# A change to a kernel

A Trainium2 kernel in raw Bass. Each change is traced through the code before it is run; then its result is given, and at the end why.

## The inputs

From the reference program:

~~~python
kernel_name = 'mk_vit_tower_d2_tok_img1024_r4_329e6b'
~~~

The reference program's inputs, by name, type and shape:

~~~text
x: float32 [32, 3, 96, 96]
L0_tok_ln1_g: float32 [768]
L0_tok_ln1_b: float32 [768]
L0_tok_W_proj: float32 [768, 256]
L0_tok_b_proj: float32 [256]
L0_tok_ln2_g: float32 [256]
L0_tok_ln2_b: float32 [256]
L0_tok_cls_token: float32 [1, 1, 256]
L0_tok_pos_emb: float32 [1, 37, 256]
L0_attn_W_Q: float32 [256, 256]
L0_attn_W_K: float32 [256, 256]
L0_attn_W_V: float32 [256, 256]
L0_attn_W_O: float32 [256, 256]
L0_attn_q_ln_w: float32 [16]
L0_attn_q_ln_b: float32 [16]
L0_attn_k_ln_w: float32 [16]
L0_attn_k_ln_b: float32 [16]
L0_attn_sparse_W_V: float32 [16, 16, 128]
L0_attn_sparse_W_O: float32 [16, 128, 16]
L0_ffn_gate_w: float32 [256, 8]
L0_ffn_w1: float32 [8, 256, 1024]
L0_ffn_b1: float32 [8, 1024]
L0_ffn_w2: float32 [8, 1024, 256]
L0_ffn_b2: float32 [8, 256]
L1_attn_W_DQ: float32 [256, 32]
L1_attn_b_DQ: float32 [32]
L1_attn_W_UQ: float32 [32, 1024]
L1_attn_b_UQ: float32 [1024]
L1_attn_W_DKV: float32 [256, 32]
L1_attn_b_DKV: float32 [32]
L1_attn_W_UK: float32 [32, 1024]
L1_attn_b_UK: float32 [1024]
L1_attn_W_UV: float32 [32, 1024]
L1_attn_b_UV: float32 [1024]
L1_attn_W_QR: float32 [32, 256]
L1_attn_b_QR: float32 [256]
L1_attn_W_KR: float32 [256, 32]
L1_attn_b_KR: float32 [32]
L1_attn_W_O: float32 [1024, 256]
L1_attn_b_O: float32 [256]
L1_ffn_router_w: float32 [16, 256]
L1_ffn_gate_up_proj: float32 [16, 256, 512]
L1_ffn_down_proj: float32 [16, 256, 256]
L1_ffn_shared_gate_w: float32 [1024, 256]
L1_ffn_shared_up_w: float32 [1024, 256]
L1_ffn_shared_down_w: float32 [256, 1024]
~~~

## The kernel

This version passes the check below. Parts that the changes do not touch are left out, as marked.

~~~python
import concourse.bass as bass
from concourse import mybir
from contextlib import ExitStack
F32 = mybir.dt.float32
BF16 = mybir.dt.bfloat16
I32 = mybir.dt.int32
U32 = mybir.dt.uint32
ALU = mybir.AluOpType
ACT = mybir.ActivationFunctionType
AX = mybir.AxisListType
P = 128
B, C, HW, PS = 32, 3, 96, 16
G = HW // PS
ED = 256
KC = ED // P
PD = C * PS * PS
PC = PD // P
NP = G * G
S = NP + 1
TOK = B * S
NT = 10
# ... lines 22 to 26 left out
E0, FF0, NT0 = 8, 1024, 17
H1, DK, DC = 8, 128, 32
E1, FF1, NT1, SF = 16, 256, 25, 1024
assert NT0 == (TOK + E0 * (P - 1)) // P and NT1 == (TOK + E1 * (P - 1)) // P
BLOCKS = [(0, 512), (512, 512), (1024, TOK - 1024)]
# ... lines 32 to 37 left out
    def did(self, ins):
        ins.then_inc(self.sem, 1)
        self.n += 1
    def wait(self):
        self.engine.wait_ge(self.sem, self.base + self.n)
def pipelined(engine, n, *stages):
    longest = max(delay for _, delay in stages)
    def step(at, r=None):
        for f, delay in stages:
            i = at - delay
            if r is not None:
                f(r * 2 + i, i % 2, r + i // 2)
            elif 0 <= i < n:
                f(i, i % 2, i // 2)
    first = (longest + 3) // 2
    for at in range(2 * first):
        step(at)
    with engine.Fori(first, n // 2) as r:
        step(0, r)
        step(1, r)
    for at in range(2 * (n // 2), n + longest):
        step(at)
def vit_tower(nc, a, out):
    ctx = ExitStack()
    with ctx:
        def sb(name, shape, dt=F32):
# ... lines 64 to 72 left out
        xn = sb("xn", [P, NT, ED])
        xT = sb("xT", [P, KC, NT * P])
        ident = sb("ident", [P, P])
# ... lines 76 to 79 left out
        before = sb("before", [P, P], BF16)
# ... lines 81 to 84 left out
        eps_col = sb("eps_col", [P, 1])
        stats = sb("stats", [P, NT, 3, 6])
        meanvar = sb("meanvar", [P, NT, 2])
        sd = sb("sd", [P, NT])
# ... lines 89 to 104 left out
        tile_e = sb("tile_e", [1, 2, NT1], I32)
        onehot_f = sb("onehot_f", [P, NT, E0])
        gate_w0 = sb("gate_w0", [P, KC, E0])
        router1 = sb("router1", [E1, ED])
        routerT1 = sb("routerT1", [P, KC, E1])
# ... lines 110 to 121 left out
        keyT = sb("keyT", [P, H1 // 2, P])
        valO = sb("valO", [P, 2, ED])
        bias_o = sb("bias_o", [P, ED])
        KB = 256
        R1, R2, R3, RE = 0, 64 * KB, 96 * KB, 156 * KB
        arena = sb("arena", [P, RE])
        arena_ap = arena[:, :]
        class Area:
            def __init__(self, start, end):
                self.next, self.end = start, end
            def take(self, *shape):
                n = 1
                for x in shape:
                    n *= x
                v = arena_ap[:, self.next:self.next + n]
                self.next += n
                assert self.next <= self.end, (self.next, self.end)
                if len(shape) == 1:
                    return v
                names = "abcd"[:len(shape)]
                return v.rearrange(f"p ({' '.join(names)}) -> p {' '.join(names)}",
                                   **{c: s for c, s in zip(names, shape)})
        w1 = arena_ap[:, R1:R1 + E0 * KC * FF0]
        w2 = arena_ap[:, R2:R2 + E0 * FF0 // P * ED]
        gate_up = arena_ap[:, R1:R1 + E1 * KC * 2 * FF1]
        down = arena_ap[:, R2:R2 + E1 * FF1 // P * ED]
        wx = Area(R2 - 8 * KB, R2)
        qT, kT, vT, woe = (wx.take(KC, ED) for _ in range(4))
# ... lines 150 to 164 left out
        woT = emb.take(KC, ED)
# ... lines 166 to 170 left out
        patch = emb1.take(2, PD)
        patchT = emb1.take(2, PC, P)
        w_proj = emb1.take(PC, ED)
        wg_proj = emb1.take(PC, ED)
# ... lines 175 to 185 left out
        yT = qn.rearrange("p c b n -> p c (b n)")
        p_ring = at0.take(2, 16, QP)
# ... lines 188 to 200 stand in the diff
        keys = at1.take(H1 // 2, B * S)
        ctx1T = at1.take(2, NT * P)
        lat_v = at1.take(2, 2, 2 * DC)
        u_ring = at1.take(2, 2, 2 * QP)
        lk_ring = at1.take(2, 2 * QP)
        p1_ring = at1.take(2, 8, QP)
# ... lines 207 to 222 stand in the diff
        x = a["x"]
# ... lines 224 to 287 left out
        def arrived(engine, name, n=None):
            engine.wait_ge(load_sem[name], 16 * (len(loads[name]) if n is None else n))
        (prep_zeroed, consts_ready, averages_ready, prep_mm, prep_out, tiled_ready, folded, ln1_stats, ln1_sd,
# ... lines 291 to 299 left out
         w_mm, w_ready, shg_mm, shu_mm, silu_ready, sT_ready, sho_mm, sho_taken, stored, xscaled) = [sem(n) for n in """
# ... lines 301 to 311 left out
        rows_loaded = [[sem(f"rows_loaded{l}{s}") for s in range(2)] for l in range(2)]
# ... lines 313 to 315 left out
        hid_ready = [sem(f"hid_ready{l}") for l in range(2)]
# ... lines 317 to 319 left out
        y_ready = [sem(f"y_ready{l}") for l in range(2)]
        y_stored = [[sem(f"y_stored{l}{s}") for s in range(2)] for l in range(2)]
        experts_done = sem("experts_done")
        spread, reshuffled, tile_order = sem("spread"), sem("reshuffled"), sem("tile_order")
        def to_tiles(c):
# ... lines 325 to 329 left out
            late_y = y[:, 1 + 4 * G:1 + 6 * G, :].rearrange("p (r w u) b -> p w u r b", r=2, w=2)
            for w in range(2):
                yield late_o[:, w], late_y[:, w]
            yield o[:, S - 1, :], y[:, 0, :]
# ... lines 334 to 348 stand in the diff
        @block.sync
        def _(sp):
            def load(name, part=slice(None)):
                with nc.allow_non_contiguous_dma(reason="columns of a few vectors"):
                    for dst, src in loads[name][part]:
                        sp.dma_start(dst, src).then_inc(load_sem[name], 16)
# ... lines 355 to 365 stand in the diff
                for n in range(0, nt_of[l], 8):
                    m = min(8, nt_of[l] - n)
                    sp.dma_start(zx[:, n:n + m, :], zero[:, 0:m * ED].rearrange("p (n e) -> p n e", e=ED))\
                      .then_inc(zero_stored, 16)
            sp.wait_ge(zero_stored, 16 * 7)
            sp.wait_ge(embedded, 1)
            load("w1", slice(0, E0 - 1))
            sp.wait_ge(qk_norm, len(QK))
            load("w2", slice(0, E0 // 2))
            sp.wait_ge(c_taken, PAIRS)
# ... lines 376 to 379 left out
            sp.wait_ge(spread, 16 * H0)
# ... lines 381 to 384 left out
            sp.wait_ge(o_mm, NT)
            load("w1", slice(E0 - 1, E0))
            load("w2", slice(E0 // 2, E0))
            def experts(l):
# ... lines 389 to 415 stand in the diff
        def _(pool):
# ... lines 417 to 488 left out
            def scatter(l):
                pool.wait_ge(slots_ready, l + 1)
                pool.wait_ge(zero_stored, 16 * 7)
                for t in range(NT):
                    n = P if t < NT - 1 else B
                    pool.indirect_dma_start(
                        out=sorted_x[l], out_offset=bass.IndirectOffsetOnAxis(
                            ap=slot[0:n, l, t:t + 1].bitcast(U32), axis=0),
                        in_=xn[0:n, t, :], in_offset=None).then_inc(scattered, 16)
            def store_rows(l):
# ... lines 499 to 505 stand in the diff
                    pool.wait_ge(y_stored[l][s], 16 * ((nt_of[l] + 1 - s) // 2))
# ... lines 507 to 516 left out
            pool.wait_ge(y_mm[0], NT0 + 1)
# ... lines 518 to 541 left out
        def _(act):
            def evacuated(sems, dst, src, **kw):
# ... lines 544 to 547 left out
            def ln1_deviation(n, t0, t1):
# ... lines 549 to 581 stand in the diff
                    evacuated(prep_out, two(dst), src)
                elif what == "router":
                    evacuated(prep_out, two(routerT1[:]), src[:, 0:KC * E1])
# ... lines 585 to 591 left out
                elif what == "keyT":
                    evacuated(prep_out, keyT[:].rearrange("p a (r n) -> p (a r) n", r=2)[:, :, 0:DC + 1],
                              src[:, 0:H1 * (DC + 1)].rearrange("p (g n) -> p g n", g=H1))
                elif what == "valO":
# ... lines 596 to 601 stand in the diff
                act.wait_ge(var_mm, v + 1)
                act.activation(sq[:, v % QKR, 0:n], bank(QKR + v % QKR)[:, 0:n], ACT.Sqrt, bias=eps_col[:, 0:1])\
                   .then_inc(sd_ready, 1)
            def key_affine(v):
                _, c, blk = QK[v]
                c0, n = BLOCKS[blk]
                act.wait_ge(qk_norm, v + 1)
                part = kn[:, c].rearrange("p b n -> p n b")[:, c0 // B:(c0 + n) // B, :]
                act.activation(part, part, ACT.Identity, scale=k_w[:, 0:1], bias=k_b[:, 0:1]).then_inc(khead_ready, 1)
            for v, (_, _, blk) in enumerate(QK):
# ... lines 612 to 615 left out
                act.activation(raw[:, v % QKR, 0:n], bank(v % QKR)[:, 0:n], ACT.Copy).then_inc(sq_ready, 1)
# ... lines 617 to 626 left out
            def queries(i, s, k):
                act.wait_ge(s_mm, i)
                for half in range(2):
                    r = slice(64 * half, 64 * half + 64)
                    act.activation(q_ring[r, s, :, :, QP * half:QP * half + S],
                                   qn[r, :, bass.ds(i * 2, 2), :], ACT.Identity,
                                   scale=q_w[r, 0:1], bias=q_b[r, 0:1]).then_inc(q_ready, 1)
            def values(i, s, k):
                act.wait_ge(v_mm, i + 2)
                act.wait_ge(c_mm, i)
                for half in range(2):
                    for j in range(2):
                        cols = lambda v: v.rearrange("p (g two d) -> p g two d", two=2, d=HD0)[:, :, half, :]
                        act.activation(cols(v_ring[64 * half:64 * half + 64, s, j, :]),
                                       cols(bank(6)[64 * j:64 * j + 64, 0:ED]), ACT.Copy).then_inc(v_ready, 1)
# ... lines 642 to 652 left out
            for dst, src in to_tiles(0):
                act.activation(dst, src, ACT.Copy).then_inc(tile_order, 1)
            layernorm(1)
            act.wait_ge(top_ready, 1)
            act.activation(logits[:, :, 0:E0], logits[:, :, 0:E0], ACT.Exp).then_inc(gate_ready, 1)
            for n in range(3):
                act.wait_ge(ohT_mm, n + 1)
                m = min(4, NT - 4 * n)
                act.activation(onehotT[0:E0, 4 * n:4 * n + m, :].rearrange("p t n -> p (t n)"),
                               bank(5 + n)[0:E0, 0:P * m], ACT.Copy).then_inc(ohT_ready, 1)
# ... lines 663 to 669 stand in the diff
                act.wait_ge(hidT_mm[0], i + 2)
# ... lines 671 to 677 stand in the diff
            act.wait_ge(at1_zeroed, 1)
            v = 0
            for which in range(2):
                for c0, n in BLOCKS:
# ... lines 682 to 686 left out
                    act.activation(dst, bank(v % 2)[:, 0:n].rearrange("p (n b) -> p n b", b=B), ACT.Identity,
                                   bias=(bias_k if which else bias_u)[:, 0:1]).then_inc(lat_ready, 1)
                    v += 1
            for v in range(12):
                c0, n = BLOCKS[v % 3]
                act.wait_ge(keys_mm, v + 1)
                act.activation(keys[:, v // 3, c0:c0 + n], bank(2 + v % 2)[:, 0:n], ACT.Copy).then_inc(keys_ready, 1)
            def queries1(i, s, k):
                act.wait_ge(s1_mm, i)
                for half in range(2):
                    r = slice(64 * half, 64 * half + 64)
                    act.activation(u_ring[r, s, :, QP * half:QP * half + QP],
                                   lat_u[r, bass.ds(i * 2, 2), :], ACT.Copy).then_inc(u_ready, 1)
            def values1(i, s, k):
                act.wait_ge(lv_mm, i + 2)
                act.wait_ge(c1_mm, i)
                for half in range(2):
                    for j in range(2):
                        act.activation(lat_v[64 * half:64 * half + 64, s, j, DC * half:DC * half + DC],
                                       bank(6)[64 * j:64 * j + 64, 0:DC], ACT.Copy).then_inc(lv_ready, 1)
# ... lines 707 to 719 left out
            for v in range(12):
                act.wait_ge(w_mm, v + 1)
                if v < 8:
                    dst = (gT if v < 4 else upT)[:, v % 4 // 2, 512 * (v % 2):512 * (v % 2) + 512]
# ... lines 724 to 750 stand in the diff
            def wide(v, n):
                return v.rearrange("p (g o) -> p g o", o=1).broadcast_to((v.shape[0], v.shape[1], n))
# ... lines 753 to 757 left out
            blk = block16[:, :, :].rearrange("p j i -> p (j i)")
            ch.did(dve.tensor_scalar(average[:], blk, 1.0 / HD0, None, ALU.mult))
            ch.wait()
            dve.tensor_tensor(out=centre[:], in0=ident[:], in1=average[:], op=ALU.subtract).then_inc(averages_ready, 1)
# ... lines 762 to 776 left out
            last.then_inc(folded, 1)
# ... lines 778 to 780 left out
            def norm1(t):
                if t >= 2:
                    dve.wait_ge(patch_mm, t - 1)
# ... lines 784 to 808 left out
            last.then_inc(ln2_stats, 1)
# ... lines 810 to 816 left out
            dve.wait_ge(ln2_sd, 1)
# ... lines 818 to 823 left out
            dve.wait_ge(prep_mm, 1 + PREP.index("mix") + 1)
            dve.scalar_tensor_tensor(out=blockM, in0=bank(7 - PREP.index("mix") % 2)[:, 0:P], scalar=1.0 / (P * P),
                                     in1=blk, op0=ALU.mult, op1=ALU.mult).then_inc(mixed, 1)
# ... lines 827 to 835 left out
            arrived(dve, "small")
# ... lines 837 to 843 stand in the diff
                        ch.did(dve.bn_stats(stats[:, t, 0, :], h[:, t, :]))
                    ch.wait()
# ... lines 846 to 852 stand in the diff
                        dve.tensor_scalar(xn[:, t, :], h[:, t, :], meanvar[:, t, 0:1], rstd[:, t:t + 1],
                                          ALU.subtract, ALU.mult).then_inc(xn_ready, 1)
            layernorm(0)
            for v, (which, c, bl) in enumerate(QK):
                c0, n = BLOCKS[bl]
# ... lines 858 to 909 left out
            def add_heads(made, taken):
                def bring(t0, t1):
# ... lines 912 to 916 left out
                    dve.wait_ge(o_taken, taken + t1)
                return bring
            dve.wait_ge(reshuffled, 16 * H0)
            for dst, src in to_tiles(1):
                dve.tensor_copy(dst, src).then_inc(tile_order, 1)
            layernorm(1, add_heads(o_mm, 0))
            def route(l):
# ... lines 924 to 930 stand in the diff
                if l:
                    dve.sem_inc(top_ready, 1)
                ch.did(dve.tensor_tensor(out=mk, in0=lg, in1=wide(top[:], E), op=ALU.is_equal))
                ch.wait()
                if l == 0:
                    dve.tensor_tensor(out=lg, in0=lg, in1=wide(top[:], E), op=ALU.subtract).then_inc(top_ready, 1)
# ... lines 937 to 986 left out
                dve.sem_inc(slots_ready, 1)
            route(0)
            def take_hid0(i, s, k):
# ... lines 990 to 1001 stand in the diff
                return dve.scalar_tensor_tensor(out=h[:, t, :], in0=src, scalar=weight[:, t:t + 1],
# ... lines 1003 to 1041 left out
                dve.reciprocal(sm1[:, s, :], sm1[:, s, :]).then_inc(p1_sum, 1)
            pipelined(dve, PAIRS, (fmax1, 0), (fctx1, 2), (fsum1, 0))
# ... lines 1044 to 1078 stand in the diff
                for n, (l, r) in enumerate(terms):
                    last = pe.matmul(dst, l, r, start=n == 0, stop=n == len(terms) - 1)
                return last
            for ahead in (v_mm, s_mm, c_mm, t_mm, lv_mm, s1_mm, c1_mm, t1_mm, *rows_mm, *hidT_mm, *y_mm):
                pe.sem_inc(ahead, 1)
            pe.wait_ge(consts_ready, 1)
            pe.wait_ge(prep_zeroed, 1)
# ... lines 1086 to 1115 stand in the diff
                    pe.wait_ge(prep_out, prep_done(n - 2))
                b = bank(7 - n % 2)
                if what in ("q", "k"):
# ... lines 1119 to 1148 left out
                elif what == "valO":
                    for hd in range(H1):
                        r, half = 32 * (hd // 2), hd % 2
# ... lines 1152 to 1159 left out
                elif what == "woe":
                    pe.wait_ge(mixed, 1)
# ... lines 1162 to 1176 stand in the diff
                if v < len(QK):
                    which, c, bl = QK[v]
                    c0, n = BLOCKS[bl]
# ... lines 1180 to 1193 left out
            def scores0(i, s, k):
                pe.wait_ge(xv_ready, i * 2 + 2)
                pe.wait_ge(v_ready, i * 4)
                product(bank(6)[:, 0:ED], [(xv[:, s, c, :], vT[:, c, :]) for c in range(KC)]).then_inc(v_mm, 1)
# ... lines 1198 to 1227 left out
            def heads_out(tokens, w, done, before_):
                for t in range(NT):
                    m = P if t < NT - 1 else B
                    if t >= 4:
                        pe.wait_ge(o_taken, before_ + t - 3)
                    product(bank(4 + t % 4)[0:m, 0:ED], [(tokens(c, t), w[:, c, :]) for c in range(2)])\
# ... lines 1234 to 1247 stand in the diff
                pe.matmul(rank, before[:], oh, start=True, stop=False)
# ... lines 1249 to 1254 left out
            pe.wait_ge(slots_ready, 1)
            for n in range(3):
                m = min(4, NT - 4 * n)
                for t in range(4 * n, 4 * n + m):
                    last = turned(bank(5 + n)[0:E0, P * (t - 4 * n):P * (t - 4 * n) + P], onehot_f[:, t, :])
                last.then_inc(ohT_mm, 1)
# ... lines 1261 to 1294 stand in the diff
                pe.matmul(bank(4 + t % 4)[:, 0:ED], onehotT[0:E0, t, :], b2[:], start=True, stop=True).then_inc(bias2_mm, 1)
            layernorm(2)
# ... lines 1297 to 1305 left out
            for v in range(12):
                c0, n = BLOCKS[v % 3]
# ... lines 1308 to 1312 left out
            def scores1(i, s, k):
                pe.wait_ge(lk_ready, i + 1)
                pe.wait_ge(lv_ready, i * 4)
                turned(bank(6)[:, 0:P], lk_ring[:, s, :]).then_inc(lv_mm, 1)
# ... lines 1317 to 1329 left out
            def context1(i, s, k):
# ... lines 1331 to 1333 left out
                for g in range(4):
                    j, half = g // 2, g % 2
# ... lines 1336 to 1338 left out
                last.then_inc(c1_mm, 1)
# ... lines 1340 to 1365 stand in the diff
                        .then_inc(shg_mm, 1)
                    if v >= 2:
# ... lines 1368 to 1403 stand in the diff
    from concourse.bass_utils import run_bass_kernel_spmd as run
# ... lines 1405 to 1414 left out
~~~

## The check

Each version is built for the chip and then run in the instruction-level simulator with its race detector on. The run must end, and the outputs must be finite and agree with the reference within bounds. A version can fail by a data race, a semaphore race, a deadlock, NaN or inf, wrong values, a read of memory that it has not written, or a refusal by the build. The simulator fills memory that was never written with NaN and refuses most reads of bytes that still belong to an earlier tile.

## Change 1, to the kernel above

~~~diff
--- before.py
+++ after.py
@@ -188,13 +188,12 @@
         pT = [at0.take(16, S) for _ in range(2)]
         mx = at0.take(2, 16)
         sm = at0.take(2, 16)
+        def rings(area, width, chunks):
+            return (area.take(2, ED), area.take(2, KC, P), area.take(2, width), area.take(2, chunks, P),
+                    area.take(2, ED))
         moe = Area(R3 + 32 * KB, RE)
         onehotT = moe.take(NT, P)
-        rows_in = moe.take(2, ED)
-        rowsT = moe.take(2, KC, P)
-        hid = moe.take(2, FF0)
-        hidT = moe.take(2, FF0 // P, P)
-        rows_out = moe.take(2, ED)
+        experts0 = rings(moe, FF0, FF0 // P)
         at1 = Area(R3, RE)
         lat_u = at1.take(B, QP)
         lat_k = at1.take(B * S)
@@ -207,16 +206,18 @@
         pT1 = [at1.take(4, 2, S) for _ in range(2)]
         mx1 = at1.take(2, 8)
         sm1 = at1.take(2, 8)
-        sh = Area(R3, R3 + 24 * KB)
+        sh = Area(R3, RE)
         gT = sh.take(KC, SF)
         upT = sh.take(KC, SF)
         dT = sh.take(SF // P, ED)
-        sh2 = Area(R3 + 24 * KB, RE)
-        sT = sh2.take(SF // P, 512)
-        sg = sh2.take(2, 512)
-        g_raw = sh2.take(SF // P, ED)
-        up_raw = sh2.take(SF // P, ED)
-        d_raw = Area(R3 + 24 * KB, RE).take(KC, SF)
+        sT = sh.take(SF // P, 512)
+        sg = sh.take(2, 512)
+        experts1 = rings(sh, 2 * FF1, FF1 // P)
+        sh_raw = Area(R2, R3)
+        g_raw = sh_raw.take(SF // P, ED)
+        up_raw = sh_raw.take(SF // P, ED)
+        d_raw = sh_raw.take(KC, SF)
+        rows_in, rowsT, hid, hidT, rows_out = zip(experts0, experts1)
         psum = ctx.enter_context(nc.psum_tensor("psum", [P, 8 * 512], F32))
         def bank(b, n=1):
             return psum[:, 512 * b:512 * (b + n)]
@@ -334,15 +335,16 @@
         gathered = [sem(f"gathered{t}") for t in range(NT)]
         silu1, mixed = sem("silu1"), sem("mixed")
         QK = [(which, c, n) for which in range(2) for c in range(KC) for n in range(len(BLOCKS))]
-        SH = [(n, f) for n in range(len(BLOCKS)) for f in range(SF // P)]
         SCALE0, SCALE1 = HD0 ** -0.5, (DK + DC) ** -0.5
-        PREP = ["q", "k", "v", "mix", "woT", "uk0", "uk1", "uq", "woe", "uv", "keyT", "router", "b1", "valO",
+        PREP = ["q", "k", "v", "woT", "uk0", "uk1", "uq", "uv", "keyT", "mix", "router", "woe", "b1", "valO",
                 "bias_o"]
+        PREP_AT = 5
         MIX = PREP.index("mix")
         def prep_done(n):
             return 1 + n + 1 - (n >= MIX)
         NCUT = 9
-        HALVES = [(0, 5), (5, NT)]
+        def halves(n):
+            return [(0, 5), (5, NT)] if n else [(0, NT)]
         e_of = [E0, E1]
         nt_of = [NT0, NT1]
         block = ctx.enter_context(nc.Block())
@@ -355,11 +357,11 @@
             load("x_a")
             load("proj")
             load("x_b")
+            load("attn0")
             sp.wait_ge(prep_zeroed, 1)
+            load("attn1")
             load("pos")
             load("cls")
-            load("attn0")
-            load("attn1")
             load("small")
             for l in range(2):
                 zx = sorted_x[l].rearrange("(n p) e -> p n e", p=P)
@@ -389,27 +391,26 @@
                 xs = sorted_x[l].rearrange("(t p) e -> p t e", p=P)
                 def front(i, s, k):
                     sp.wait_ge(rows_mm[l], i)
-                    sp.dma_start(rows_in[:, s:s + 1, :], xs[:, bass.ds(i, 1), :]).then_inc(rows_loaded[l][s], 16)
+                    sp.dma_start(rows_in[l][:, s:s + 1, :], xs[:, bass.ds(i, 1), :]).then_inc(rows_loaded[l][s], 16)
                 sp.wait_ge(scattered, 16 * NT * (l + 1))
                 pipelined(sp, nt_of[l], (front, 0))
             experts(0)
             sp.wait_ge(y_mm[0], NT0 + 1)
             for t in range(NT):
                 sp.wait_ge(gathered[t], 16)
+            load("shared")
             load("gate_up")
+            sp.wait_ge(w_mm, 12)
             load("down")
-            sp.wait_ge(o1_mm, NT)
-            load("shared", slice(0, 2))
-            load("shared", slice(2, 3))
-            sp.wait_ge(sho_mm, NT)
             experts(1)
             n = 0
             for t, nt, j, tok in token_runs():
                 if j == 0:
-                    sp.wait_ge(experts_done, t + nt)
+                    sp.wait_ge(experts_done, NT)
+                    sp.wait_ge(sho_taken, t + nt)
                 sp.dma_start(out[:, tok:tok + nt, :], h[32 * j:32 * j + 32, t:t + nt, :]).then_inc(stored, 16)
                 n += 1
-            sp.wait_ge(experts_done, NT)
+            sp.wait_ge(sho_taken, NT)
             sp.dma_start(out[:, 0, :], h[0:32, NT - 1, :]).then_inc(stored, 16)
             sp.wait_ge(stored, 16 * (n + 1))
         @block.gpsimd
@@ -499,7 +500,7 @@
                 ys = sorted_y[l].rearrange("(t p) e -> p t e", p=P)
                 def store(i, s, k):
                     pool.wait_ge(y_ready[l], i + 1)
-                    pool.dma_start(ys[:, bass.ds(i, 1), :], rows_out[:, s:s + 1, :]).then_inc(y_stored[l][s], 16)
+                    pool.dma_start(ys[:, bass.ds(i, 1), :], rows_out[l][:, s:s + 1, :]).then_inc(y_stored[l][s], 16)
                 pipelined(pool, nt_of[l], (store, 0))
             def gather(l):
                 for s in range(2):
@@ -549,33 +550,12 @@
                 act.wait_ge(ln1_stats, n + 1)
                 act.activation(sd[:, t0:t1], meanvar[:, t0:t1, 1], ACT.Sqrt, bias=eps_col[:, 0:1])\
                    .then_inc(ln1_sd, 1)
-            ln1_deviation(0, 0, G)
-            for t in range(NCUT):
-                act.wait_ge(patch_mm, t + 1)
-                if t >= 2:
-                    act.wait_ge(z_mm, t - 1)
-                act.activation(patchT[:, t % 2].rearrange("p c n -> p (c n)"),
-                               bank(2 * (t % 2), 2)[:, 0:PD], ACT.Copy).then_inc(patchT_ready, 1)
-                if t == G - 1:
-                    ln1_deviation(1, G, NCUT)
-            act.wait_ge(ln2_stats, 1)
-            act.activation(sd[:, 0:NCUT], meanvar[:, 0:NCUT, 1], ACT.Sqrt, bias=eps_col[:, 0:1]).then_inc(ln2_sd, 1)
-            def layernorm(n):
-                for half, (t0, t1) in enumerate(HALVES):
-                    act.wait_ge(ln_stats, 2 * n + half + 1)
-                    act.activation(sd[:, t0:t1], meanvar[:, t0:t1, 1], ACT.Sqrt, bias=eps_col[:, 0:1])\
-                       .then_inc(ln_sd, 1)
-                    for t in range(t0, t1):
-                        act.wait_ge(xT_mm, NT * n + t + 1)
-                        act.activation(xT[:, :, P * t:P * t + P],
-                                       bank(t % 4)[:, 0:KC * P].rearrange("p (k n) -> p k n", k=KC),
-                                       ACT.Copy).then_inc(xT_ready, 1)
-            pb = lambda n: bank(7 - n % 2)
-            for n, what in enumerate(PREP):
+            def prep_out_of_psum(n):
+                what = PREP[n]
                 if what == "mix":
-                    continue
+                    return
                 act.wait_ge(prep_mm, n + 2)
-                src = pb(n)
+                src = bank(7 - n % 2)
                 two = lambda v: v.rearrange("p k e -> p (k e)")
                 if what in ("q", "k", "v", "woT", "woe"):
                     dst = {"q": qT, "k": kT, "v": vT, "woT": woT, "woe": woe}[what]
@@ -596,6 +576,32 @@
                     evacuated(prep_out, two(valO[:]), src)
                 elif what == "bias_o":
                     evacuated(prep_out, bias_o[:], src[:, 0:ED])
+            ln1_deviation(0, 0, G)
+            for t in range(NCUT):
+                act.wait_ge(patch_mm, t + 1)
+                if t >= 2:
+                    act.wait_ge(z_mm, t - 1)
+                act.activation(patchT[:, t % 2].rearrange("p c n -> p (c n)"),
+                               bank(2 * (t % 2), 2)[:, 0:PD], ACT.Copy).then_inc(patchT_ready, 1)
+                if t == G - 1:
+                    ln1_deviation(1, G, NCUT)
+                if t >= PREP_AT:
+                    for n in range(2 * (t - PREP_AT), 2 * (t - PREP_AT) + 2):
+                        prep_out_of_psum(n)
+            act.wait_ge(ln2_stats, 1)
+            act.activation(sd[:, 0:NCUT], meanvar[:, 0:NCUT, 1], ACT.Sqrt, bias=eps_col[:, 0:1]).then_inc(ln2_sd, 1)
+            def layernorm(n):
+                for half, (t0, t1) in enumerate(halves(n)):
+                    act.wait_ge(ln_stats, 2 * n + half + (n == 0))
+                    act.activation(sd[:, t0:t1], meanvar[:, t0:t1, 1], ACT.Sqrt, bias=eps_col[:, 0:1])\
+                       .then_inc(ln_sd, 1)
+                    for t in range(t0, t1):
+                        act.wait_ge(xT_mm, NT * n + t + 1)
+                        act.activation(xT[:, :, P * t:P * t + P],
+                                       bank(t % 3)[:, 0:KC * P].rearrange("p (k n) -> p k n", k=KC),
+                                       ACT.Copy).then_inc(xT_ready, 1)
+            for n in range(2 * (NCUT - PREP_AT), len(PREP)):
+                prep_out_of_psum(n)
             layernorm(0)
             def sd_of(v):
                 n = BLOCKS[QK[v][2]][1]
@@ -663,7 +669,7 @@
             act.wait_ge(slots_ready, 1)
             def xfront(i, s, k):
                 act.wait_ge(rows_mm[0], i + 2)
-                act.activation(rowsT[:, s], bank(0)[:, 0:KC * P].rearrange("p (k n) -> p k n", k=KC), ACT.Copy)\
+                act.activation(rowsT[0][:, s], bank(0)[:, 0:KC * P].rearrange("p (k n) -> p k n", k=KC), ACT.Copy)\
                    .then_inc(rowsT_ready[0], 1)
             def xback(i, s, k):
                 e = act.value_load(tile_e[0:1, 0, bass.ds(i, 1)], min_val=0, max_val=E0 - 1)
@@ -671,7 +677,7 @@
                 act.wait_ge(y_mm[0], i)
                 b1f = b1T[:, :, :].rearrange("p e c -> p (e c)")
                 for c in range(FF0 // P):
-                    act.activation(hidT[:, s, c, :], bank(4, 2)[:, P * c:P * c + P], ACT.Gelu,
+                    act.activation(hidT[0][:, s, c, :], bank(4, 2)[:, P * c:P * c + P], ACT.Gelu,
                                    bias=b1f[:, bass.ds(e * (FF0 // P) + c, 1)]).then_inc(hidT_ready[0], 1)
             pipelined(act, NT0, (xfront, 0), (xback, 2))
             layernorm(2)
@@ -724,27 +730,30 @@
                 else:
                     dst = dT[:, 2 * (v - 8):2 * (v - 8) + 2, :].rearrange("p c e -> p (c e)")
                 act.activation(dst, bank(v % 2), ACT.Copy).then_inc(w_ready, 1)
-            for v, (blk, f) in enumerate(SH):
-                n = BLOCKS[blk][1]
-                act.wait_ge(shg_mm, v + 1)
-                if v >= 2:
-                    act.wait_ge(sT_ready, v - 1)
-                act.activation(sg[:, v % 2, 0:n], bank(v % 2)[:, 0:n], ACT.Silu).then_inc(silu_ready, 1)
-            act.wait_ge(slots_ready, 2)
+            def silus(bl):
+                n = BLOCKS[bl][1]
+                for v in range(bl * (SF // P), (bl + 1) * (SF // P)):
+                    act.wait_ge(shg_mm, v + 1)
+                    if v >= 2:
+                        act.wait_ge(sT_ready, v - 1)
+                    act.activation(sg[:, v % 2, 0:n], bank(v % 2)[:, 0:n], ACT.Silu).then_inc(silu_ready, 1)
+            silus(0)
             def xfront1(i, s, k):
                 act.wait_ge(rows_mm[1], i + 2)
-                act.activation(rowsT[:, s], bank(0)[:, 0:KC * P].rearrange("p (k n) -> p k n", k=KC), ACT.Copy)\
+                act.activation(rowsT[1][:, s], bank(0)[:, 0:KC * P].rearrange("p (k n) -> p k n", k=KC), ACT.Copy)\
                    .then_inc(rowsT_ready[1], 1)
             def xsilu1(i, s, k):
                 act.wait_ge(hid_mm[1], i + 1)
                 act.wait_ge(hid_ready[1], i)
-                act.activation(hid[:, s, 0:FF1], bank(2 + s)[:, 0:FF1], ACT.Silu).then_inc(silu1, 1)
+                act.activation(hid[1][:, s, 0:FF1], bank(2 + s)[:, 0:FF1], ACT.Silu).then_inc(silu1, 1)
             def xback1(i, s, k):
                 act.wait_ge(hidT_mm[1], i + 2)
                 act.wait_ge(y_mm[1], i)
-                act.activation(hidT[:, s, 0:2, :].rearrange("p c n -> p (c n)"), bank(4)[:, 0:2 * P], ACT.Copy)\
+                act.activation(hidT[1][:, s, 0:2, :].rearrange("p c n -> p (c n)"), bank(4)[:, 0:2 * P], ACT.Copy)\
                    .then_inc(hidT_ready[1], 1)
             pipelined(act, NT1, (xfront1, 0), (xback1, 2), (xsilu1, 1))
+            silus(1)
+            silus(2)
         @block.vector
         def _(dve):
             ch = Chain(dve, sem("dve_chain"))
@@ -837,7 +846,7 @@
             dve.tensor_tensor(out=k_of[:], in0=block16[:, 0:4, 0], in1=block16[:, 4:8, 0], op=ALU.add)\
                .then_inc(khead_ready, 1)
             def layernorm(n, bring=None):
-                for half, (t0, t1) in enumerate(HALVES):
+                for half, (t0, t1) in enumerate(halves(n)):
                     if bring:
                         bring(t0, t1)
                     for t in range(t0, t1):
@@ -846,7 +855,7 @@
                     for t in range(t0, t1):
                         last = dve.bn_aggr(meanvar[:, t, :], stats[:, t, 0, :])
                     last.then_inc(ln_stats, 1)
-                    dve.wait_ge(ln_sd, 2 * n + half + 1)
+                    dve.wait_ge(ln_sd, 2 * n + half + (n == 0))
                     ch.did(dve.reciprocal(rstd[:, t0:t1], sd[:, t0:t1]))
                     ch.wait()
                     for t in range(t0, t1):
@@ -924,7 +933,7 @@
                 E, nt = e_of[l], nt_of[l]
                 lg, mk, oh = logits[:, :, 0:E], mask[:, :, 0:E], onehot[:, :, 0:E]
                 dve.wait_ge(logits_mm, l + 1)
-                ch.did(dve.tensor_copy(lg, bank(4)[:, 0:NT * E].rearrange("p (t e) -> p t e", e=E)))
+                ch.did(dve.tensor_copy(lg, bank(3)[:, 0:NT * E].rearrange("p (t e) -> p t e", e=E)))
                 ch.wait()
                 ch.did(dve.tensor_reduce(top[:], lg, axis=AX.X, op=ALU.max))
                 ch.wait()
@@ -990,12 +999,12 @@
                 dve.wait_ge(hidT_mm[0], i)
                 for half in range(2):
                     dve.wait_ge(hid_mm[0], i * 2 + half + 1)
-                    dve.tensor_copy(hid[:, s, 512 * half:512 * half + 512], bank(2 + half)).then_inc(hid_ready[0], 1)
+                    dve.tensor_copy(hid[0][:, s, 512 * half:512 * half + 512], bank(2 + half)).then_inc(hid_ready[0], 1)
             def take_y(l):
                 def body(i, s, k):
                     dve.wait_ge(y_mm[l], i + 2)
                     dve.wait_ge(y_stored[l][s], k * 16)
-                    dve.tensor_copy(rows_out[:, s, :], bank(6)[:, 0:ED]).then_inc(y_ready[l], 1)
+                    dve.tensor_copy(rows_out[l][:, s, :], bank(6)[:, 0:ED]).then_inc(y_ready[l], 1)
                 return body
             pipelined(dve, NT0, (take_hid0, 1), (take_y(0), 2))
             def add_gated(src, t):
@@ -1044,35 +1053,42 @@
             layernorm(3, add_heads(o1_mm, 2 * NT))
             dve.wait_ge(xT_mm, 4 * NT)
             route(1)
-            t_done = 0
-            v = 0
-            for bl, (c0, n) in enumerate(BLOCKS):
+            def shared_hidden(bl):
+                n = BLOCKS[bl][1]
+                if bl:
+                    dve.wait_ge(sho_mm, 4 * bl)
                 for f in range(SF // P):
+                    v = bl * (SF // P) + f
                     dve.wait_ge(silu_ready, v + 1)
                     dve.wait_ge(shu_mm, v + 1)
-                    if bl and f == 0:
-                        dve.wait_ge(sho_mm, t_done)
                     dve.tensor_tensor(out=sT[:, f, 0:n], in0=bank(2 + v % 2)[:, 0:n], in1=sg[:, v % 2, 0:n],
                                       op=ALU.mult).then_inc(sT_ready, 1)
-                    v += 1
+            def shared_out(bl):
+                c0, n = BLOCKS[bl]
                 for t in range(c0 // P, (c0 + n + P - 1) // P):
                     m = min(P, TOK - t * P)
                     dve.wait_ge(sho_mm, t + 1)
                     dve.tensor_tensor(out=h[0:m, t, :], in0=h[0:m, t, :], in1=bank(4 + t % 4)[0:m, 0:ED], op=ALU.add)\
                        .then_inc(sho_taken, 1)
-                    t_done = t + 1
+            shared_hidden(0)
+            shared_out(0)
             def take_hid1(i, s, k):
                 dve.wait_ge(hidT_mm[1], i)
                 dve.wait_ge(silu1, i + 1)
-                dve.tensor_tensor(out=hid[:, s, FF1:2 * FF1], in0=bank(2 + s)[:, FF1:2 * FF1], in1=hid[:, s, 0:FF1],
+                dve.tensor_tensor(out=hid[1][:, s, FF1:2 * FF1], in0=bank(2 + s)[:, FF1:2 * FF1], in1=hid[1][:, s, 0:FF1],
                                   op=ALU.mult).then_inc(hid_ready[1], 1)
             pipelined(dve, NT1, (take_hid1, 1), (take_y(1), 3))
-            dve.wait_ge(sho_taken, NT)
+            shared_hidden(1)
+            dve.wait_ge(sho_taken, 4)
             for t in range(NT):
                 m = P if t < NT - 1 else B
                 dve.wait_ge(gathered[t], 2 * 16)
                 dve.tensor_tensor(out=h[0:m, t, :], in0=h[0:m, t, :], in1=xn[0:m, t, :], op=ALU.add)\
                    .then_inc(experts_done, 1)
+            dve.wait_ge(experts_done, NT)
+            shared_out(1)
+            shared_hidden(2)
+            shared_out(2)
         @block.tensor
         def _(pe):
             def product(dst, terms):
@@ -1086,30 +1102,17 @@
             arrived(pe, "proj")
             product(bank(6)[:, 0:ED], [(ln1_b[:, c:c + 1].broadcast_to((P, P)), w_proj[:, c, :]) for c in range(PC)]
                     + [(ones_row[0:1, :], b_proj[0:1, :])]).then_inc(prep_mm, 1)
-            pe.wait_ge(folded, 1)
-            for t in range(NCUT + 1):
-                if t < NCUT:
-                    pe.wait_ge(patch_ready, t + 1)
-                    if t >= 2:
-                        pe.wait_ge(patchT_ready, t - 1)
-                    for c in range(PC):
-                        last = pe.transpose(bank(2 * (t % 2), 2)[:, P * c:P * c + P], patch[:, t % 2, P * c:P * c + P],
-                                            ident[:])
-                    last.then_inc(patch_mm, 1)
-                if t:
-                    u = t - 1
-                    pe.wait_ge(patchT_ready, u + 1)
-                    if u >= 2:
-                        pe.wait_ge(z_taken, u - 1)
-                    product(bank(4 + u % 2)[:, 0:ED], [(patchT[:, u % 2, c, :], wg_proj[:, c, :]) for c in range(PC)])\
-                        .then_inc(z_mm, 1)
-            arrived(pe, "attn0")
-            arrived(pe, "attn1")
-            arrived(pe, "small")
-            pe.wait_ge(averages_ready, 1)
             def turned(dst, src, ident_n=P):
                 return pe.transpose(dst, src, ident[0:ident_n, 0:ident_n])
-            for n, what in enumerate(PREP):
+            def prep_step(n):
+                what = PREP[n]
+                if n == 0:
+                    arrived(pe, "attn0")
+                    pe.wait_ge(averages_ready, 1)
+                elif what == "uk0":
+                    arrived(pe, "attn1")
+                elif what == "router":
+                    arrived(pe, "small")
                 if n >= 2:
                     if n - 2 == MIX:
                         pe.wait_ge(mixed, 1)
@@ -1162,15 +1165,48 @@
                     for m in range(KC):
                         last = pe.matmul(b[:, ED * m:ED * m + ED], blockM, woT[:, m, :], start=True, stop=True)
                 last.then_inc(prep_mm, 1)
-            def layernorm(n):
+            pe.wait_ge(folded, 1)
+            for t in range(NCUT + 1):
+                if t < NCUT:
+                    pe.wait_ge(patch_ready, t + 1)
+                    if t >= 2:
+                        pe.wait_ge(patchT_ready, t - 1)
+                    for c in range(PC):
+                        last = pe.transpose(bank(2 * (t % 2), 2)[:, P * c:P * c + P], patch[:, t % 2, P * c:P * c + P],
+                                            ident[:])
+                    last.then_inc(patch_mm, 1)
+                if t:
+                    u = t - 1
+                    pe.wait_ge(patchT_ready, u + 1)
+                    if u >= 2:
+                        pe.wait_ge(z_taken, u - 1)
+                    product(bank(4 + u % 2)[:, 0:ED], [(patchT[:, u % 2, c, :], wg_proj[:, c, :]) for c in range(PC)])\
+                        .then_inc(z_mm, 1)
+                if t >= PREP_AT:
+                    for n in range(2 * (t - PREP_AT), 2 * (t - PREP_AT) + 2):
+                        prep_step(n)
+            for n in range(2 * (NCUT + 1 - PREP_AT), len(PREP)):
+                prep_step(n)
+            def layernorm(n, router=None):
+                def route_tile(t):
+                    if router is not None:
+                        E = router.shape[2]
+                        last = product(bank(3)[:, E * t:E * t + E], [(xT[:, k, P * t:P * t + P], router[:, k, :])
+                                                                     for k in range(KC)])
+                        if t == NT - 1:
+                            last.then_inc(logits_mm, 1)
                 for t in range(NT):
                     pe.wait_ge(xn_ready, NT * n + t + 1)
-                    if t >= 4:
-                        pe.wait_ge(xT_ready, NT * n + t - 3)
+                    if t >= 3:
+                        pe.wait_ge(xT_ready, NT * n + t - 2)
                     for k in range(KC):
-                        last = turned(bank(t % 4)[:, P * k:P * k + P], xn[:, t, P * k:P * k + P])
+                        last = turned(bank(t % 3)[:, P * k:P * k + P], xn[:, t, P * k:P * k + P])
                     last.then_inc(xT_mm, 1)
+                    if t >= 2:
+                        route_tile(t - 2)
                 pe.wait_ge(xT_ready, NT * (n + 1))
+                route_tile(NT - 2)
+                route_tile(NT - 1)
             layernorm(0)
             pe.wait_ge(prep_out, prep_done(len(PREP) - 1))
             for v in range(len(QK) + 1):
@@ -1234,14 +1270,26 @@
                         .then_inc(done, 1)
             pe.wait_ge(tile_order, 8)
             heads_out(lambda c, t: ctxT[:, c, P * t:P * t + (P if t < NT - 1 else B)], woe, o_mm, 0)
-            layernorm(1)
+            layernorm(1, gate_w0)
+            def turn_shared_weights():
+                arrived(pe, "shared")
+                for v in range(12):
+                    if v >= 2:
+                        pe.wait_ge(w_ready, v - 1)
+                    for q in range(4):
+                        if v < 8:
+                            f, m = 4 * (v % 2) + q, v % 4 // 2
+                            src = (g_raw if v < 4 else up_raw)[:, f, P * m:P * m + P]
+                        else:
+                            f, m = 2 * (v - 8) + q // 2, q % 2
+                            src = d_raw[:, m, P * f:P * f + P]
+                        last = turned(bank(v % 2)[:, P * q:P * q + P], src)
+                    last.then_inc(w_mm, 1)
+                pe.wait_ge(w_ready, 12)
             def route(l):
                 E = e_of[l]
-                w = gate_w0 if l == 0 else routerT1
-                for t in range(NT):
-                    last = product(bank(4)[:, E * t:E * t + E], [(xT[:, k, P * t:P * t + P], w[:, k, :])
-                                                                 for k in range(KC)])
-                last.then_inc(logits_mm, 1)
+                if l:
+                    turn_shared_weights()
                 pe.wait_ge(onehot_ready, l + 1)
                 oh = onehot[:, :, 0:E]
                 rank = bank(5)[:, 0:NT * E].rearrange("p (t e) -> p t e", e=E)
@@ -1261,34 +1309,39 @@
             pe.wait_ge(ohT_ready, 3)
             arrived(pe, "w1")
             arrived(pe, "w2")
+            expert = {}
+            def expert_of(l, use):
+                def body(i, s, k):
+                    expert[use] = pe.value_load(tile_e[0:1, l, bass.ds(i, 1)], min_val=0, max_val=e_of[l] - 1)
+                return body
             def turn_rows(l):
                 def body(i, s, k):
                     pe.wait_ge(rows_loaded[l][s], k * 16 + 16)
                     pe.wait_ge(rowsT_ready[l], i)
                     for c in range(KC):
-                        last = turned(bank(0)[:, P * c:P * c + P], rows_in[:, s, P * c:P * c + P])
+                        last = turned(bank(0)[:, P * c:P * c + P], rows_in[l][:, s, P * c:P * c + P])
                     last.then_inc(rows_mm[l], 1)
                 return body
             def hidden0(i, s, k):
-                e = pe.value_load(tile_e[0:1, 0, bass.ds(i, 1)], min_val=0, max_val=E0 - 1)
+                e = expert["hidden"]
                 pe.wait_ge(rowsT_ready[0], i + 1)
                 for half in range(2):
                     pe.wait_ge(hid_ready[0], i * 2 + half)
-                    product(bank(2 + half), [(rowsT[:, s, c, :], w1[:, bass.ds(e * (KC * FF0) + FF0 * c + 512 * half, 512)])
+                    product(bank(2 + half), [(rowsT[0][:, s, c, :], w1[:, bass.ds(e * (KC * FF0) + FF0 * c + 512 * half, 512)])
                                              for c in range(KC)]).then_inc(hid_mm[0], 1)
             def turn_hidden0(i, s, k):
                 pe.wait_ge(hid_ready[0], i * 2 + 2)
                 pe.wait_ge(hidT_ready[0], i * 8)
                 for c in range(FF0 // P):
-                    last = turned(bank(4, 2)[:, P * c:P * c + P], hid[:, s, P * c:P * c + P])
+                    last = turned(bank(4, 2)[:, P * c:P * c + P], hid[0][:, s, P * c:P * c + P])
                 last.then_inc(hidT_mm[0], 1)
             def out0(i, s, k):
-                e = pe.value_load(tile_e[0:1, 0, bass.ds(i, 1)], min_val=0, max_val=E0 - 1)
+                e = expert["out"]
                 pe.wait_ge(hidT_ready[0], i * 8 + 8)
                 pe.wait_ge(y_ready[0], i)
-                product(bank(6)[:, 0:ED], [(hidT[:, s, c, :], w2[:, bass.ds(e * (FF0 // P * ED) + ED * c, ED)])
+                product(bank(6)[:, 0:ED], [(hidT[0][:, s, c, :], w2[:, bass.ds(e * (FF0 // P * ED) + ED * c, ED)])
                                            for c in range(FF0 // P)]).then_inc(y_mm[0], 1)
-            pipelined(pe, NT0, (turn_rows(0), 0), (turn_hidden0, 2), (hidden0, 1), (out0, 2))
+            pipelined(pe, NT0, (expert_of(0, "hidden"), 1), (expert_of(0, "out"), 2), (turn_rows(0), 0), (turn_hidden0, 2), (hidden0, 1), (out0, 2))
             pe.wait_ge(y_ready[0], NT0)
             for t in range(NT):
                 pe.wait_ge(o_taken, NT + max(0, t - 3))
@@ -1340,26 +1393,12 @@
             pipelined(pe, PAIRS, (turn1, 2), (scores1, 0), (context1, 2))
             pe.wait_ge(c1_taken, 2 * PAIRS)
             heads_out(lambda c, t: ctx1T[:, c, P * t:P * t + (P if t < NT - 1 else B)], valO, o1_mm, 2 * NT)
-            layernorm(3)
+            layernorm(3, routerT1)
             route(1)
-            arrived(pe, "shared")
-            pe.wait_ge(slots_ready, 2)
-            for v in range(12):
-                if v >= 2:
-                    pe.wait_ge(w_ready, v - 1)
-                for q in range(4):
-                    if v < 8:
-                        f, m = 4 * (v % 2) + q, v % 4 // 2
-                        src = (g_raw if v < 4 else up_raw)[:, f, P * m:P * m + P]
-                    else:
-                        f, m = 2 * (v - 8) + q // 2, q % 2
-                        src = d_raw[:, m, P * f:P * f + P]
-                    last = turned(bank(v % 2)[:, P * q:P * q + P], src)
-                last.then_inc(w_mm, 1)
-            pe.wait_ge(w_ready, 12)
-            v = 0
-            for bl, (c0, n) in enumerate(BLOCKS):
+            def shared_block(bl):
+                c0, n = BLOCKS[bl]
                 for f in range(SF // P):
+                    v = bl * (SF // P) + f
                     if v >= 2:
                         pe.wait_ge(silu_ready, v - 1)
                     product(bank(v % 2)[:, 0:n], [(gT[:, k, P * f:P * f + P], xT[:, k, c0:c0 + n]) for k in range(KC)])\
@@ -1368,36 +1407,40 @@
                         pe.wait_ge(sT_ready, v - 1)
                     product(bank(2 + v % 2)[:, 0:n], [(upT[:, k, P * f:P * f + P], xT[:, k, c0:c0 + n])
                                                       for k in range(KC)]).then_inc(shu_mm, 1)
-                    v += 1
-                pe.wait_ge(sT_ready, v)
+                pe.wait_ge(sT_ready, (bl + 1) * (SF // P))
+                pe.wait_ge(slots_ready, 2)
                 for t in range(c0 // P, (c0 + n + P - 1) // P):
                     m = min(P, TOK - t * P)
                     if t >= 4:
                         pe.wait_ge(sho_taken, t - 3)
                     product(bank(4 + t % 4)[0:m, 0:ED], [(sT[:, f, P * t - c0:P * t - c0 + m], dT[:, f, :])
                                                          for f in range(SF // P)]).then_inc(sho_mm, 1)
-            pe.wait_ge(sho_taken, NT)
+            shared_block(0)
+            pe.wait_ge(sho_taken, 4)
             arrived(pe, "gate_up")
             arrived(pe, "down")
             def hidden1(i, s, k):
-                e = pe.value_load(tile_e[0:1, 1, bass.ds(i, 1)], min_val=0, max_val=E1 - 1)
+                e = expert["hidden"]
                 pe.wait_ge(rowsT_ready[1], i + 1)
                 pe.wait_ge(hid_ready[1], i)
-                product(bank(2 + s), [(rowsT[:, s, c, :], gate_up[:, bass.ds(e * (KC * 2 * FF1) + 2 * FF1 * c, 2 * FF1)])
+                product(bank(2 + s), [(rowsT[1][:, s, c, :], gate_up[:, bass.ds(e * (KC * 2 * FF1) + 2 * FF1 * c, 2 * FF1)])
                                       for c in range(KC)]).then_inc(hid_mm[1], 1)
             def turn_hidden1(i, s, k):
                 pe.wait_ge(hid_ready[1], i + 2)
                 pe.wait_ge(hidT_ready[1], i)
                 for c in range(FF1 // P):
-                    last = turned(bank(4)[:, P * c:P * c + P], hid[:, s, FF1 + P * c:FF1 + P * c + P])
+                    last = turned(bank(4)[:, P * c:P * c + P], hid[1][:, s, FF1 + P * c:FF1 + P * c + P])
                 last.then_inc(hidT_mm[1], 1)
             def out1(i, s, k):
-                e = pe.value_load(tile_e[0:1, 1, bass.ds(i, 1)], min_val=0, max_val=E1 - 1)
+                e = expert["out"]
                 pe.wait_ge(hidT_ready[1], i + 1)
                 pe.wait_ge(y_ready[1], i)
-                product(bank(6)[:, 0:ED], [(hidT[:, s, c, :], down[:, bass.ds(e * (FF1 // P * ED) + ED * c, ED)])
+                product(bank(6)[:, 0:ED], [(hidT[1][:, s, c, :], down[:, bass.ds(e * (FF1 // P * ED) + ED * c, ED)])
                                            for c in range(FF1 // P)]).then_inc(y_mm[1], 1)
-            pipelined(pe, NT1, (turn_rows(1), 0), (turn_hidden1, 2), (hidden1, 1), (out1, 3))
+            pipelined(pe, NT1, (expert_of(1, "hidden"), 1), (expert_of(1, "out"), 3), (turn_rows(1), 0), (turn_hidden1, 2), (hidden1, 1), (out1, 3))
+            pe.wait_ge(y_ready[1], NT1)
+            shared_block(1)
+            shared_block(2)
 def kernel(**inputs):
     import numpy as np
     import concourse.bacc as bacc
~~~

### Trace

1. Hunks in order.
- Arena: `experts0`/`experts1` rings, `sh` and `sh_raw`, tuples `rows_in` to `rows_out`.
- `PREP` reordered, `PREP_AT = 5`, and `halves(n)` replaces `HALVES`.
- SP: load order, `w_mm` wait before `down`, output waits on `sho_taken`.
- Pool: `rows_out[l]`.
- ACT: prep copies inside the patch loop, `layernorm` on `bank(t % 3)`, `silus` split around expert layer 1.
- DVE: `ln_stats`/`ln_sd` counts, logits from `bank(3)`, shared blocks reordered.
- PE: `prep_step` interleaved, `layernorm(n, router)` with `route_tile`, `turn_shared_weights` in `route(1)`, `expert_of`, `shared_block`.

2. Do the new areas fit? In floats, gT, upT and dT take 6144, sT 4096, sg 1024. `rings(sh, 512, 2)` takes 512+512+1024+512+512 = 3072. The total is 14336 against RE-R3 = 15360, so 4 KiB is free. `sh_raw` takes 6144 of 8192. w2 is 16384 long, ending at R3+32 KB, where `moe` begins. The sum fits.

3. Can the shared raw loads hit live w2? SP issues `load("shared")` after `wait_ge(y_mm[0], NT0 + 1)` = 18, which is PE's initial 1 plus 17 products, so w2 has no more readers. `down` overlies the raw weights and is loaded after `w_mm` 12, the last transpose. Closed by those two waits.

4. Do the LayerNorm counts agree? Call n=0 has one section: DVE raises `ln_stats` to 1 and ACT waits 0+0+1 = 1. Call 1 waits 2 and 3, call 2 waits 4 and 5, call 3 waits 6 and 7. Each matches one increment per section; `ln_sd` mirrors it.

5. Does interleaved prep deadlock? At PE t=5, z of tile 4 is issued and then prep 0 and 1; ACT t=5 copies `patchT` 5 and then takes prep 0 and 1. At PE t=6, prep 2 needs `prep_out` of 0, already made. At t=9, PE issues z of tile 8 before prep 8 and 9; ACT has taken prep 0 to 7 and then waits `ln2_stats`, which needs that z. DVE takes "mix" (n=9) with `prep_mm` 11 from bank 6, and PE prep 11, "woe", waits `mixed`. Patch work uses banks 0 to 5 and prep 6 and 7. No cycle shows.

6. PE `layernorm`: is bank reuse guarded? At t=3, bank 0 is written again after `xT_ready >= NT*n + 1`, meaning ACT has copied tile 0. At t=9 the wait is NT*n+7, tile 6 copied, and 9%3 = 6%3 = 0. The transposes are guarded.

7. Is the same wait enough for `route_tile(t - 2)`? It reads `xT[:, k, P * t:P * t + P]` for its own tile. ACT writes that tile after `xT_mm >= NT * n + t + 1` and raises `xT_ready` once per tile. Take `layernorm(1, gate_w0)`: `xT_ready` is 10 after call 0. At t=0 and t=1 PE waits only `xn_ready` 11 and 12. At t=2 it waits `xn_ready` 13, transposes into bank 2, raises `xT_mm` to 13, and calls `route_tile(0)`. `if t >= 3` has not held yet, so no `xT_ready` wait has been made in this call. `route_tile(0)` needs `xT_ready` 11. `product` contains only matmuls.

8. At t=3 the wait is 10+3-2 = 11, covering tile 0, while `route_tile(1)` reads tile 1 and needs 12. In general reading tile t-2 needs NT*n+t-1 and the wait gives NT*n+t-2, one short.

9. Can another chain order the access? `xn_ready` comes from DVE. For tiles 0 to 4 it follows `ln_sd` of the first section, which ACT raises before any xT copy of this call. It therefore says nothing of tile 0's copy. For t=5, DVE waited for the second `ln_sd`, issued on ACT after the copies of tiles 0 to 4, so tile 3 has incidental cover there. Tile 0 at t=2 and tiles 1 and 2 at t=3 and 4 have none. At t=7, `route_tile(5)` has cover only for tile 4. The final `pe.wait_ge(xT_ready, NT * (n + 1))` comes before only the last two route tiles.

10. Is this a real conflict on memory? ACT writes `xT[:, :, 0:128]` from bank 0, PE reads the same SBUF bytes as the stationary operand, and no semaphore lies between the write's completion and the read. The Trainium skill's architecture overview says engines run in parallel and synchronise only through semaphores. PE's own queue order concerns its matmuls, not ACT's copy. The old router ran after `xT_ready >= NT * (n + 1)`; moving it into the loop left that wait behind.

11. The remaining places. Bank 3 for logits: DVE copies it before `onehot_ready`, which PE awaits before shared block 0 writes bank 3. `turn_shared_weights` uses banks 0 and 1 after `xT_ready` covers all LayerNorm copies. ACT writes gT, which lies over lat_u, after `w_mm`, which follows PE's waits on `u_ready`. Banks 4 to 7 are written by `sho` after `slots_ready` 2; the rank code between is left out.

12. Expert layer 1: PE waits `sho_taken` 4 before bank 4 and 6 reuse, and `y_ready[1]` NT1 before shared block 1. `silus(1)` follows ACT's expert loop, as `shared_hidden(1)` follows DVE's. `expert_of` runs earlier in each step than its user at the same delay. Output stores wait both `experts_done` NT and `sho_taken`. None of these stops the run before LayerNorm 1.

13. The unguarded xT read is met first in `layernorm(1, gate_w0)` and is unordered on every schedule, recurring in `layernorm(3, routerT1)`. Stale xT values could also give wrong routing, but the race detector should object first. The forecast is a data race between ACT's write of xT and PE's router matmul.

Verdict before the run: it fails with a data race (chance of passing: 4 in 100).

### Result

The version failed with a data race.

~~~text
RaceCondition: Single-core race (core 0)
WRITE(xT) without proper synchronization with prior op READ(xT) which is PE instruction #757, but this WRITE is only synchronized with PE instructions through #752.
Prior Instruction I-3791 :  PE Matmult out=[dt.float32@psum_set+1536:[[4096, 128], [1, 8]]] in=[dt.float32@gate_w0_set:[[16, 128], [1, 8]], dt.float32@xT_set:[[2560, 128], [1, 128]]] start_tensor_calc=True stop_tensor_calc=False tile_size=(128, 128) tile_position=(0, 0) 
Current Instruction I-1078 : ACT Activation wait:S[xT_mm]>=11 out=[dt.float32@xT_set:[[2560, 128], [1280, 2], [1, 128]]] in=[dt.float32@psum_set:[[4096, 128], [1, 256]], 0, 1, 0] func=ActivationFunctionType.Copy  update:S[xT_ready]++1
~~~

## Trying a fix

Step 7 found this. PE #757 is `route_tile(0)` in bank 3, psum offset 1536. ACT's Activation, after `xT_mm` >= 11, writes tile 0 but is synchronized with PE only through #752. A wait inside `route_tile` mends every tile and both router calls.

~~~diff
--- before.py
+++ after.py
@@ -1191,4 +1191,5 @@
                 def route_tile(t):
                     if router is not None:
+                        pe.wait_ge(xT_ready, NT * n + t + 1)
                         E = router.shape[2]
                         last = product(bank(3)[:, E * t:E * t + E], [(xT[:, k, P * t:P * t + P], router[:, k, :])
~~~

Each router product now waits for the count ACT reaches on copying that tile, so its read follows the write. Later overwrites follow it through `xT_mm`. No deadlock arises: PE has already issued the transposes for tile t-2, and ACT needs nothing after them. The remaining risk is a hidden fault in left-out code or the rearranged second expert layer; the printed bank and arena reuse appears ordered. Chance of passing: 84 in 100.

The patched version passed the check.

The pass confirms that a wait inside `route_tile` removes the reported race and that no further fault stops this run; the patched version was not run on a chip. The patch cures the fault and keeps the interleaving. It asks at t for `NT * n + t - 1`, the same count that the bank wait asks before the transposes at t+1, so those transposes gain no stricter wait.

## Why change 1 failed

When one engine writes SBUF bytes that another engine reads or writes, the two accesses must be ordered by a semaphore wait, or a chain of waits, that covers the earlier one. The rule comes from the code and the Trainium skill's architecture overview: engines run in parallel, and only semaphores order them. Before the change, routing came after `pe.wait_ge(xT_ready, NT * (n + 1))`, which covered all tiles. On a chip PE could read `xT` left by the previous LayerNorm and compute wrong logits (not run).

The trace in hindsight. The forecast was right. Step 7 decided it, with tile 0 at t=2 and no `xT_ready` wait. Steps 8 and 9 added the count that is one short and showed that `xn_ready` orders nothing for tiles 0 to 2.

The result settles tile 0 of `layernorm(1, gate_w0)`. Tiles 1, 2, 5, 6 and 7 of that call and tiles 0, 1, 2, 5, 6 and 7 of `layernorm(3, routerT1)` follow from the same code and were not run separately in the failing version. Tiles 3 and 4 are covered through `xn_ready`, and tiles 8 and 9 by the wait after the loop; in the patched version the same wait covers both calls. The pass of the patched version also agrees with steps 2 to 6, 11 and 12 on space, counts and deadlock, as far as the simulator goes. Step 11 rested partly on the left-out rank code.

To carry over. When a consumer is moved from after a loop into it, check that on every trip some wait, or chain of waits, covers the tile that it reads; a bank-reuse wait that covers only older tiles does not.
